# A change to a kernel

A Trainium2 kernel in Tile for eight cores. Each change is traced through the code before it is run; then its result is given, and at the end why.

## The inputs

From the reference program:

~~~python
kernel_name = 'mk_vit_tower_cls_d1_tok_img1024_r4_618f38'
~~~

The reference program's inputs, by name, type and shape, before any split over the cores:

~~~text
x: bfloat16 [32, 3, 96, 96]
cls_tok: bfloat16 [1, 1, 256]
L0_tok_W: bfloat16 [768, 256]
L0_tok_b: bfloat16 [256]
L0_tok_cls_token: bfloat16 [1, 1, 256]
L0_tok_pos_embedding: bfloat16 [1, 37, 256]
L0_tok_gamma: bfloat16 [256]
L0_tok_beta: bfloat16 [256]
L0_attn_Wq: bfloat16 [256, 512]
L0_attn_bq: bfloat16 [512]
L0_attn_Wk: bfloat16 [256, 512]
L0_attn_bk: bfloat16 [512]
L0_attn_Wv: bfloat16 [256, 512]
L0_attn_bv: bfloat16 [512]
L0_attn_Wo: bfloat16 [512, 256]
L0_attn_bo: bfloat16 [256]
L0_attn_alpha: bfloat16 [8, 64]
L0_attn_aug_param: bfloat16 [1, 8, 64]
L0_attn_ln_scale: bfloat16 [256]
L0_attn_ln_bias: bfloat16 [256]
L0_ffn_wg: bfloat16 [256, 8]
L0_ffn_w1: bfloat16 [8, 256, 512]
L0_ffn_w3: bfloat16 [8, 256, 512]
L0_ffn_w2: bfloat16 [8, 512, 256]
~~~

## The kernel

This version passes the check below.

~~~python
import ml_dtypes
import numpy as np
import concourse.bass as bass
from concourse import mybir
BF = mybir.dt.bfloat16
F32 = mybir.dt.float32
ACT = mybir.ActivationFunctionType
ALU = mybir.AluOpType
AX = mybir.AxisListType
NT = 152
NB = 76
S = 38
E = 256
ET = mybir.EngineType
GROUPS = [list(range(8))]
RANK_ACT = (0, 1, 5, 6, 7)
RANK_DVE = (2, 3, 9)
RANK_POOL = (4, 8)
def input_shard_spec():
    return {"x": (("core_a", "core_b", "hbm"), None, None, None)}
def _consts():
    b = np.zeros((128, 3 * 128 + 32 + 16 + 3 * NT), np.float32)
    b[:, 0:128] = np.eye(128) - 1.0 / 256
    b[:, 128:256] = -1.0 / 256
    b[:, 256:384] = 1.0 / 256
    for hc in range(4):
        for p in range(128):
            b[p, 384 + hc * 8 + 2 * hc + p // 64] = 0.125
    for p in range(128):
        b[p, 416 + p % 16] = 1.0
    for t in range(NT):
        pos = t % S
        if pos == 1:
            b[0, 432 + t] = 1.0
        elif pos > 1:
            b[1, 432 + t] = 1.0
        if pos:
            b[2 + pos - 1, 432 + t] = 1.0
        b[0 if pos == 0 else 1, 432 + NT + t] = 1.0
    b[2, 432 + 2 * NT : 432 + 3 * NT] = 2.0
    lim = np.zeros((8, 128, 10), np.float32)
    for r in range(8):
        for p in range(128):
            for c in range(10):
                t = c * 16 + p % 16
                dup = t < NT and t % S < 2
                off = 4 * r + t // S if dup else 0
                eq = 32 if dup else 1
                if c not in RANK_ACT:
                    lim[r, p, c] = 1023.5 - off
                else:
                    lim[r, p, c] = 2 * (1023 - off) - 1216 + eq + 1
    eye = np.eye(128, dtype=np.float32)
    return eye.astype(ml_dtypes.bfloat16), b.astype(ml_dtypes.bfloat16), eye[:NB, :NB].copy(), lim
def kernel(tc, ins, outs):
    nc = tc.nc
    out = outs[0]
    id_np, cb_np, idf_np, lim_np = _consts()
    id_d = nc.inline_tensor(id_np, name="cid")
    cb_d = nc.inline_tensor(cb_np, name="cbf")
    idf_d = nc.inline_tensor(idf_np, name="cidf")
    lim_d = nc.inline_tensor(lim_np, name="clim")
    pid = nc.sync.partition_id()
    def row(v):
        return v.rearrange("(a e) -> a e", a=1)
    with (
        tc.sbuf_pool(name="w", bufs=1) as wp,
        tc.sbuf_pool(name="a", bufs=1) as ap,
    ):
        X = wp.tile([72, 1536], BF, name="X")
        nc.sync.dma_start(X[:], ins["x"].rearrange("b c (h i) w -> (b c h) (i w)", i=16))
        nc.scalar.preload_act_table_set("abs_reciprocal_sqrt_and_small")
        idb = wp.tile([128, 128], BF, name="idb")
        nc.sync.dma_start(idb[:], id_d[:, :])
        W = [wp.tile([128, 3, E], BF, name=f"W{i}") for i in range(2)]
        Wsrc = ins["L0_tok_W"].rearrange("(c i p) e -> p i c e", p=128, i=2)
        for i in range(2):
            nc.sync.dma_start(W[i][:], Wsrc[:, i])
        cb = wp.tile([128, cb_np.shape[1]], BF, name="cb")
        nc.sync.dma_start(cb[:], cb_d[:, :])
        R = wp.tile([39, E], BF, name="R")
        VE = wp.tile([4, E], BF, name="VE")
        VS = wp.tile([2, E], BF, name="VS")
        nc.gpsimd.dma_start(VE[3:4, :], row(ins["L0_tok_gamma"]))
        nc.gpsimd.dma_start(VE[0:1, :], ins["cls_tok"][0, :, :])
        nc.gpsimd.dma_start(VE[1:2, :], row(ins["L0_tok_beta"]))
        nc.gpsimd.dma_start(VE[2:3, :], row(ins["L0_attn_bo"]))
        nc.gpsimd.dma_start(VS[0:1, :], row(ins["L0_attn_ln_scale"]))
        nc.gpsimd.dma_start(VS[1:2, :], row(ins["L0_attn_ln_bias"]))
        nc.sync.dma_start(R[2:39, :], ins["L0_tok_pos_embedding"][0, :, :])
        nc.sync.dma_start(R[0:1, :], ins["L0_tok_cls_token"][0, :, :])
        nc.sync.dma_start(R[1:2, :], row(ins["L0_tok_b"]))
        V = wp.tile([12, 128], BF, name="V")
        bqk = wp.tile([1, 2, 512], BF, name="bqk")
        Wqkv = [wp.tile([128, 2, 512], BF, name="t_" + n) for n in "qkv"]
        Wo = wp.tile([128, 4, E], BF, name="Wo")
        def load_qkv(i):
            nc.sync.dma_start(
                Wqkv[i][:], ins["L0_attn_W" + "qkv"[i]].rearrange("(p k) n -> p k n", k=2)
            )
        nc.sync.dma_start(V[0:4, :], ins["L0_attn_bv"].rearrange("(a p) -> a p", p=128))
        load_qkv(0)
        nc.sync.dma_start(Wo[:], ins["L0_attn_Wo"].rearrange("(k p) e -> p k e", p=128))
        nc.sync.dma_start(V[4:8, :], ins["L0_attn_alpha"].rearrange("(a b) d -> a (b d)", b=2))
        nc.sync.dma_start(
            V[8:12, :], ins["L0_attn_aug_param"].rearrange("o (a b) d -> (o a) (b d)", b=2)
        )
        load_qkv(1)
        for i, n in enumerate(["L0_attn_bq", "L0_attn_bk"]):
            nc.sync.dma_start(bqk[:, i, :], row(ins[n]))
        load_qkv(2)
        wg = wp.tile([128, 2, 8], BF, name="wg")
        nc.sync.dma_start(wg[:], ins["L0_ffn_wg"].rearrange("(p k) n -> p k n", k=2))
        idf = wp.tile([NB, NB], F32, name="idf")
        nc.sync.dma_start(idf[:], idf_d[:, :])
        lim = wp.tile([128, 10], F32, name="lim")
        nc.sync.dma_start(lim[:], lim_d[bass.ds(pid, 1), :, :].rearrange("a p c -> (a p) c"))
        w13 = []
        for e in range(8):
            t = wp.tile([128, 2, 2, 512], BF, name=f"w13_{e}")
            for i, nm in enumerate(("w1", "w3")):
                nc.sync.dma_start(
                    t[:, i], ins["L0_ffn_" + nm][e, :, :].rearrange("(p k) n -> p k n", k=2)
                )
            w13.append(t)
        w2a = wp.tile([128, 8, 4, E], BF, name="w2a")
        w2 = [w2a[:, e] for e in range(8)]
        ident = idb[:]
        cdo = cb[:, 0:256]
        cdiag, coff, cmean = cb[:, 0:128], cb[:, 128:256], cb[:, 256:384]
        ind = cb[:, 384:416].rearrange("p (a b) -> p a b", b=8)
        ejj = cb[:, 416:432]
        psel = cb[0:39, 432 : 432 + NT]
        csel = cb[0:2, 432 + NT : 432 + 2 * NT]
        bsel = cb[0:3, 432 + 2 * NT : 432 + 3 * NT]
        h2 = ap.tile([128, 2, NT], BF, name="h2")
        x3 = ap.tile([128, 2, NT], BF, name="x3")
        mine = ap.tile([128, 160], F32, name="mine")
        every = ap.tile([128, 8, NT], F32, name="every")
        sbc = ap.tile([128, 8, NT], BF, name="sbc")
        own = ap.tile([128, 10], F32, name="own")
        nown = ap.tile([128, 10], F32, name="nown")
        ones = wp.tile([128, 256], BF, name="ones")
        PIECES = ((0, NB), (NB, 26), (NB + 26, 25), (NB + 51, 25))
        fall = [ap.tile([n, 8, E], BF, name=f"fall{b}") for b, (_, n) in enumerate(PIECES)]
        with tc.collective(
            replica_groups=GROUPS, shared_outs=[every[:]] + [f[:] for f in fall], sems=5
        ) as cc:
            with (
                tc.psum_pool(name="psa", bufs=1) as pp,
                tc.manual_schedule(engines={ET.PE, ET.Activation, ET.DVE, ET.Pool}),
            ):
                nc.vector.memset(ones[:], 1.0)
                PTs = wp.tile([128, 6, 4, S], BF, name="PTs")
                nc.vector.memset(PTs[:, :, :, 0:2], 0.0)
                epsc = wp.tile([128, 2], F32, name="epsc")
                nc.vector.memset(epsc[:, 0:1], 1e-5)
                nc.vector.memset(epsc[:, 1:2], 4e-6)
                data0 = wp.tile([128, 4, NT], F32, name="data0")
                nc.vector.memset(data0[:], 1.0)
                nc.vector.memset(data0[:].rearrange("p c (b s) -> p (c b) s", s=S)[:, :, 0:1], 0.0)
                nc.vector.memset(mine[:, NT:160], 0.0)
                spare = pp.tile([128, 512], F32, name="spare")
                first = pp.tile([128, 512], F32, name="first", tag="sm", bufs=2)
                def big(name):
                    return pp.tile([128, 2, NT], F32, name=name, tag="big", bufs=5)
                def warm(n, to=spare):
                    for _ in range(n):
                        nc.tensor.matmul(
                            to[:, 0:256], ones[:, 0:128], ones[:, 0:256], start=True, stop=True,
                            skip_group_check=True,
                        )
                def small(shape, name, dt=F32):
                    return pp.tile(shape, dt, name=name, tag="sm", bufs=2)
                def mm(o, l, r, start, stop=True):
                    nc.tensor.matmul(o, l, r, start=start, stop=stop, skip_group_check=True)
                blk = [slice(0, NB), slice(NB, NT)]
                def pair(name):
                    return [pp.tile([128, 2, NB], F32, name=f"{name}{b}", tag="big", bufs=5) for b in range(2)]
                def rstd(cen, eps, nm, n_warm=3):
                    sqs, vs_, rs = [], [], []
                    for b in range(2):
                        sq = ap.tile([128, 2, NB], BF, name=f"sq{nm}{b}")
                        nc.scalar.activation(sq[:], cen[b][:], ACT.Square)
                        sqs.append(sq)
                    warm(n_warm)
                    for b in range(2):
                        ps = small([128, NB], f"var{nm}{b}")
                        for k in range(2):
                            mm(ps[:], cmean, sqs[b][:, k, :], k == 0, k == 1)
                        vs_.append(ps)
                    for b in range(2):
                        r = ap.tile([128, NB], BF, name=f"rstd{nm}{b}")
                        nc.scalar.activation(
                            r[:], vs_[b][:], ACT.Abs_reciprocal_sqrt, bias=epsc[:, eps : eps + 1]
                        )
                        rs.append(r[:].unsqueeze(1).to_broadcast([128, 2, NB]))
                    return rs
                def normal(dst, cen, rs):
                    for b in range(2):
                        nc.vector.tensor_tensor(dst[:, :, blk[b]], cen[b][:], rs[b], op=ALU.mult)
                def softmax8(src, nm, between):
                    mx = ap.tile([NB, 2], F32, name="mx_" + nm)
                    ex = ap.tile([NB, 2, 8], F32, name="ex_" + nm)
                    sm = ap.tile([NB, 2], F32, name="sm_" + nm)
                    nc.vector.tensor_reduce(mx[:], src, axis=AX.X, op=ALU.max, negate=True)
                    for b in range(2):
                        nc.scalar.activation(
                            ex[:, b, :], src[:, b, :], ACT.Exp, bias=mx[:, b : b + 1],
                            accum_out=sm[:, b : b + 1],
                        )
                    between()
                    return ex, sm
                Xv = X[:].rearrange("p (h i w j) -> p h w i j", h=2, i=8, j=16)
                Xp = [ap.tile([72, 6, 128], BF, name=f"Xp{i}") for i in range(2)]
                for ih in range(2):
                    nc.vector.tensor_copy(Xp[ih][:].rearrange("p w (i j) -> p w i j", j=16), Xv[:, ih])
                pts = []
                warm(2, first)
                warm(10)
                for ih in range(2):
                    pt = pp.tile([128, 6, 72], BF, name=f"pt{ih}", tag="big", bufs=5)
                    pts.append(pt)
                    for w in range(6):
                        nc.tensor.transpose(pt[:, w, :], Xp[ih][:, w, :], ident[0:72, 0:72])
                    for c in range(3):
                        src = pt[:].rearrange("p w (b c h) -> p c b h w", b=4, c=3)[:, c]
                        dst = PTs[:, c * 2 + ih, :, 2:].rearrange("p b (h w) -> p b h w", w=6)
                        if ih:
                            nc.scalar.copy(dst, src)
                        else:
                            nc.vector.tensor_copy(dst, src)
                warm(1)
                PTf = PTs[:].rearrange("p k b s -> p k (b s)")
                px = [pp.tile([128, NT], F32, name=f"px{m}", tag="big", bufs=5) for m in range(2)]
                Rv = R[:].rearrange("p (q k) -> p k q", k=2)
                for ih in range(2):
                    for c in range(3):
                        for m in range(2):
                            mm(
                                px[m][:], W[ih][:, c, :].rearrange("p (q k) -> p k q", k=2)[:, m, :],
                                PTf[:, c * 2 + ih, :], ih == 0 and c == 0, False,
                            )
                for m in range(2):
                    mm(px[m][:], Rv[:, m, :], psel, False)
                xb = ap.tile([128, 2, NT], BF, name="xb")
                nc.vector.tensor_copy(xb[:, 0, :], px[0][:])
                nc.scalar.copy(xb[:, 1, :], px[1][:])
                vps = small([128, 32], "vps", BF)
                for k in range(2):
                    nc.tensor.transpose(
                        vps[:, 4 * k : 4 * k + 4],
                        VE[:].rearrange("r (q k) -> r k q", k=2)[:, k, :], ident[0:4, 0:4],
                    )
                colE = wp.tile([128, 2, 4], F32, name="colE")
                nc.vector.tensor_copy(
                    colE[:], vps[:, 0:8].rearrange("p (k c) -> p k c", k=2)
                )
                cg = wp.tile([128, 2, 256], BF, name="cg")
                cs = wp.tile([128, 2, 256], BF, name="cs")
                for k in range(2):
                    nc.gpsimd.tensor_scalar(
                        cg[:, k, :], cdo, colE[:, k, 3:4], 0.0, op0=ALU.mult, op1=ALU.add
                    )
                rmean = ap.tile([3, 1], F32, name="rmean")
                rc = ap.tile([3, E], BF, name="rc")
                nc.vector.tensor_reduce(rmean[:], VE[0:3, :], axis=AX.X, op=ALU.add)
                nc.vector.tensor_scalar(rmean[:], rmean[:], -1.0 / E, None, op0=ALU.mult)
                nc.vector.tensor_scalar(rc[:], VE[0:3, :], rmean[:], None, op0=ALU.add)
                warm(2)
                cen1 = pair("cen1")
                for b in range(2):
                    for k in range(2):
                        for m in range(2):
                            mm(cen1[b][:, m, :], cdiag if m == k else coff, xb[:, k, blk[b]], k + m == 0, k == 1)
                r1 = rstd(cen1, 0, "1")
                warm(3)
                z = ap.tile([128, 2, NT], BF, name="z")
                normal(z, cen1, r1)
                vps2 = small([128, 32], "vps2", BF)
                nc.tensor.transpose(vps2[:, 0:12], V[:], ident[0:12, 0:12])
                for k in range(2):
                    nc.tensor.transpose(
                        vps2[:, 12 + 2 * k : 14 + 2 * k],
                        VS[:].rearrange("r (q k) -> r k q", k=2)[:, k, :], ident[0:2, 0:2],
                    )
                cols = wp.tile([128, 12], F32, name="cols")
                colS = wp.tile([128, 2, 2], F32, name="colS")
                nc.vector.tensor_copy(cols[:], vps2[:, 0:12])
                nc.vector.tensor_copy(colS[:], vps2[:, 12:16].rearrange("p (k c) -> p k c", k=2))
                cen2 = pair("cen2")
                rcv = rc[:].rearrange("r (q k) -> r k q", k=2)
                for b in range(2):
                    for m in range(2):
                        mm(cen2[b][:, m, :], rcv[0:2, m, :], csel[:, blk[b]], m == 0, False)
                for b in range(2):
                    for k in range(2):
                        for m in range(2):
                            mm(
                                cen2[b][:, m, :], cg[:, k, 0:128] if m == k else cg[:, k, 128:256],
                                z[:, k, blk[b]], False, k == 1,
                            )
                dec = wp.tile([128, 4], F32, name="dec")
                omd = wp.tile([128, 4], F32, name="omd")
                augh = wp.tile([128, 4], F32, name="augh")
                bvo = wp.tile([128, 4], F32, name="bvo")
                tdec = wp.tile([128, 4], F32, name="tdec")
                nc.gpsimd.tensor_scalar(augh[:], cols[:, 8:12], 0.5, 0.0, op0=ALU.mult, op1=ALU.add)
                r2 = rstd(cen2, 0, "2")
                hb = ap.tile([128, 2, NT], BF, name="hb")
                hbias = wp.tile([128, 2, 2], F32, name="hbias")
                nc.vector.tensor_tensor(
                    hbias[:], colE[:, :, 0:2], colS[:, :, 1:2].to_broadcast([128, 2, 2]), op=ALU.add
                )
                for k in range(2):
                    nc.gpsimd.tensor_scalar(
                        hb[:, k, :], z[:, k, :], colE[:, k, 3:4], hbias[:, k, 1:2],
                        op0=ALU.mult, op1=ALU.add,
                    )
                    nc.gpsimd.tensor_copy(
                        hb[:, k, :].rearrange("p (b s) -> p b s", s=S)[:, :, 0],
                        hbias[:, k, 0:1].to_broadcast([128, 4]),
                    )
                nc.scalar.preload_act_table_set("exp_and_others")
                x1 = ap.tile([128, 2, NT], BF, name="x1")
                womean = ap.tile([128, 4], F32, name="womean")
                for hc in range(4):
                    if hc == 3:
                        normal(x1, cen2, r2)
                    nc.vector.tensor_reduce(womean[:, hc : hc + 1], Wo[:, hc, :], axis=AX.X, op=ALU.add)
                nc.vector.tensor_scalar(womean[:], womean[:], -1.0 / E, None, op0=ALU.mult)
                woc = wp.tile([128, 4, E], BF, name="woc")
                qs = ap.tile([128, 4, NT], BF, name="qs")
                vs = ap.tile([128, 4, NT], BF, name="vs")
                qk = ap.tile([128, 4, NT], BF, name="qk")
                def proj(i, j, ps=None):
                    fresh = ps is None
                    if fresh:
                        ps = big(f"qkv{i}{j}")
                    for b in range(2) if i + j == 0 else (None,):
                        cols_ = slice(0, NT) if b is None else blk[b]
                        for m in range(2):
                            for k in range(2):
                                mm(
                                    ps[:, m, cols_], Wqkv[i][:, k, (2 * j + m) * 128 : (2 * j + m + 1) * 128],
                                    x1[:, k, cols_], fresh and k == 0, k == 1,
                                )
                    return ps
                pqk = []
                def decay():
                    nc.scalar.activation(tdec[:], cols[:, 4:8], ACT.Tanh, scale=0.5)
                    nc.gpsimd.tensor_scalar(omd[:], tdec[:], -1.0, 1.0, op0=ALU.mult, op1=ALU.add)
                    nc.gpsimd.tensor_scalar(dec[:], tdec[:], 0.5, 0.5, op0=ALU.mult, op1=ALU.add)
                    nc.gpsimd.tensor_tensor(bvo[:], cols[:, 0:4], omd[:], op=ALU.mult)
                    for hc in range(4):
                        nc.gpsimd.tensor_scalar(
                            data0[:, hc, :], data0[:, hc, :], dec[:, hc : hc + 1], 0.0,
                            op0=ALU.mult, op1=ALU.add,
                        )
                    for hc in range(2, 4):
                        nc.gpsimd.tensor_scalar(
                            woc[:, hc, :], Wo[:, hc, :], 1.0, womean[:, hc : hc + 1], op0=ALU.mult, op1=ALU.add
                        )
                    for k in range(2):
                        nc.gpsimd.tensor_scalar(
                            cs[:, k, :], cdo, colS[:, k, 0:1], 0.0, op0=ALU.mult, op1=ALU.add
                        )
                def bias_qk(i, j):
                    ps = small([128, 2, NT], "qk11") if i and j else big(f"qk{i}{j}")
                    for m in range(2):
                        mm(
                            ps[:, m, :], bqk[:, i, (2 * j + m) * 128 : (2 * j + m + 1) * 128],
                            ones[0:1, 0:NT], m == 0, False,
                        )
                    pqk.append(ps)
                bias_qk(0, 0), bias_qk(1, 0), bias_qk(0, 1), bias_qk(1, 1)
                for j in range(2):
                    pq = proj(0, j, pqk[2 * j])
                    pk = proj(1, j, pqk[2 * j + 1])
                    hc = slice(2 * j, 2 * j + 2)
                    if j == 0:
                        nc.vector.tensor_copy(qs[:, hc, :], pq[:])
                        decay()
                    else:
                        nc.scalar.copy(qs[:, hc, :], pq[:])
                    nc.vector.tensor_tensor(qk[:, hc, :], pk[:], qs[:, hc, :], op=ALU.mult)
                def evict_v(j, pv):
                    for m in range(2):
                        hc = 2 * j + m
                        nc.scalar.activation(
                            vs[:, hc, :], pv[:, m, :], ACT.Identity, bias=bvo[:, hc : hc + 1],
                            scale=omd[:, hc : hc + 1],
                        )
                th = ap.tile([128, 4, NT], BF, name="th")
                pv0 = proj(2, 0)
                evict_v(0, pv0)
                pv1 = proj(2, 1)
                dots = small([NB, 2, 8], "dots")
                for b in range(2):
                    for hc in range(4):
                        mm(
                            dots[:, b, :], qk[:, hc, b * NB : (b + 1) * NB], ind[:, hc, :],
                            hc == 0, hc == 3,
                        )
                for hc in range(2):
                    nc.vector.tensor_scalar(
                        woc[:, hc, :], Wo[:, hc, :], womean[:, hc : hc + 1], None, op0=ALU.add
                    )
                def evict_v1(m):
                    nc.vector.tensor_scalar(
                        vs[:, 2 + m, :], pv1[:, m, :], omd[:, 2 + m : 3 + m], bvo[:, 2 + m : 3 + m],
                        op0=ALU.mult, op1=ALU.add,
                    )
                ex, sm = softmax8(dots[:], "a", lambda: evict_v1(0))
                at = ap.tile([NB, 2, 8], BF, name="at")
                for b in range(2):
                    nc.vector.reciprocal(sm[:, b : b + 1], sm[:, b : b + 1])
                for b in range(2):
                    nc.vector.tensor_scalar(at[:, b, :], ex[:, b, :], sm[:, b : b + 1], None, op0=ALU.mult)
                evict_v1(1)
                wov = woc[:].rearrange("p c (q k) -> p c k q", k=2)
                ao = pair("ao")
                for b in range(2):
                    for m in range(2):
                        mm(ao[b][:, m, :], rcv[:, m, :], bsel[:, blk[b]], m == 0, False)
                def ao_ones(hc):
                    for m in range(2):
                        for b in range(2):
                            mm(ao[b][:, m, :], wov[:, hc, m, :], ones[:, 0:NB], False, False)
                ao_ones(0), ao_ones(1)
                warm(7)
                atbs = []
                for j in range(2):
                    atb = big(f"atb{j}")
                    atbs.append(atb)
                    for hc in (2 * j, 2 * j + 1):
                        for b in range(2):
                            for q in range(2):
                                mm(
                                    atb[64 * q : 64 * q + 64, hc % 2, b * NB : (b + 1) * NB],
                                    at[:, b, 2 * hc + q : 2 * hc + q + 1].to_broadcast([NB, 64]),
                                    ident[0:NB, 0:NB], True,
                                )
                for hc in range(4):
                    nc.scalar.activation(
                        th[:, hc, :], qs[:, hc, :], ACT.Tanh, scale=augh[:, hc : hc + 1]
                    )
                nc.scalar.preload_act_table_set("abs_reciprocal_sqrt_and_small")
                cen4 = pair("cen4")
                ao_ones(2), ao_ones(3)
                for b in range(2):
                    for m in range(2):
                        for k in range(2):
                            mm(cen4[b][:, m, :], cdiag if m == k else coff, hb[:, k, blk[b]], m + k == 0, False)
                for hc in range(4):
                    for m in range(2):
                        for b in range(2):
                            mm(ao[b][:, m, :], wov[:, hc, m, :], th[:, hc, blk[b]], False, False)
                u = ap.tile([128, 4, NT], BF, name="u")
                st_ = ap.tile([128, 4, NT], BF, name="states")
                o = ap.tile([128, 4, NT], BF, name="o")
                def scan(hc):
                    nc.vector.tensor_tensor_scan(
                        st_[:, hc, :], data0[:, hc, :], u[:, hc, :], 0.0, op0=ALU.mult, op1=ALU.add
                    )
                nc.vector.tensor_tensor(u[:, 0:2, :], vs[:, 0:2, :], atbs[0][:], op=ALU.mult)
                nc.vector.tensor_tensor(u[:, 2:4, :], vs[:, 2:4, :], atbs[1][:], op=ALU.mult)
                scan(0)
                scan(1)
                scan(2)
                scan(3)
                for hc in range(4):
                    eng = nc.gpsimd if hc < 2 else nc.vector
                    eng.tensor_tensor(o[:, hc, :], st_[:, hc, :], qs[:, hc, :], op=ALU.mult)
                    if hc < 2:
                        for m in range(2):
                            for b in range(2):
                                mm(ao[b][:, m, :], wov[:, hc, m, :], o[:, hc, blk[b]], False, False)
                for b in range(2):
                    for hc in (2, 3):
                        for m in range(2):
                            mm(ao[b][:, m, :], wov[:, hc, m, :], o[:, hc, blk[b]], False, hc == 3)
                r3 = rstd(ao, 1, "3", 2)
                t3 = ap.tile([128, 2, NT], BF, name="t3")
                warm(5)
                normal(t3, ao, r3)
                for b in range(2):
                    for k in range(2):
                        for m in range(2):
                            mm(
                                cen4[b][:, m, :], cs[:, k, 0:128] if m == k else cs[:, k, 128:256],
                                t3[:, k, blk[b]], False, k == 1,
                            )
                for k in range(2):
                    nc.vector.scalar_tensor_tensor(
                        h2[:, k, :], t3[:, k, :], colS[:, k, 0:1], hb[:, k, :],
                        op0=ALU.mult, op1=ALU.add,
                    )
                r4 = rstd(cen4, 0, "4")
                nc.scalar.preload_act_table_set("exp_and_others")
                normal(x3, cen4, r4)
                warm(7)
            g_all = ap.tile([128, 8, 4, NT], BF, name="g_all")
            cnt = ap.tile([128, 10], F32, name="cnt")
            evf = every[:].rearrange("p r t -> p (r t)")
            with (
                tc.psum_pool(name="psf", bufs=1, reuse_waits="tile") as pf,
                tc.manual_schedule(engines={ET.PE, ET.Activation, ET.DVE, ET.Pool}),
            ):
                half = {}
                xs = []
                def W(e, parts=(0, 1)):
                    half.setdefault(e, [None, None, None])
                    for i in parts:
                        ps = pf.tile([128, 2, 512], F32, name="p", tag="p", bufs=3)
                        wv = w13[e][:, i].rearrange("p k (q m) -> p k m q", m=4)
                        for m in range(4):
                            for k in range(2):
                                nc.tensor.matmul(
                                    ps[:, m // 2, (m % 2) * NT : (m % 2 + 1) * NT], wv[:, k, m, :],
                                    (x3 if e == 0 and i == 1 else xs[e])[:, k, :], start=(k == 0), stop=(k == 1),
                                )
                        half[e][i] = ps[:, :, 0 : 2 * NT]
                lg = pf.tile([NB, 2, 8], F32, name="lg", tag="mp", bufs=1)
                for b in range(2):
                    for k in range(2):
                        mm(lg[:, b, :], x3[:, k, b * NB : (b + 1) * NB], wg[:, k, :], k == 0, k == 1)
                ex, sm = softmax8(lg[:], "e", lambda: None)
                sp3 = pf.tile([128, 2, 512], F32, name="sps3", tag="p", bufs=3)
                sp12 = pf.tile([128, 2, 512], F32, name="sps12", tag="p", bufs=3)
                W(0, (1,))
                nc.scalar.preload_act_table_set("silu_and_others")
                screp = ap.tile([NB, 2, 8, 16], F32, name="screp")
                scb = ap.tile([NB, 2, 8], BF, name="scb")
                for b in range(2):
                    nc.vector.reciprocal(sm[:, b : b + 1], sm[:, b : b + 1])
                    nc.vector.tensor_scalar(
                        screp[:, b], ex[:, b, :].unsqueeze(2).to_broadcast([NB, 8, 16]), sm[:, b : b + 1], None,
                        op0=ALU.mult,
                    )
                nc.gpsimd.tensor_tensor(
                    scb[:], ex[:], sm[:].unsqueeze(2).to_broadcast([NB, 2, 8]), op=ALU.mult
                )
                for b in range(2):
                    scT = pf.tile([128, NB], F32, name=f"scT{b}", tag=("y", "mp")[b], bufs=1)
                    nc.tensor.transpose(
                        scT[:],
                        screp[:, b, :, :].rearrange("t e j -> t (e j)"), idf[:],
                    )
                    nc.vector.tensor_copy(mine[:, b * NB : (b + 1) * NB], scT[:])
                sp0 = pf.tile([128, 512], F32, name="sps0", tag="y", bufs=1)
                spss = [
                    t[:, 0 : 2 * NT].rearrange("p (i t) -> p i t", i=2)
                    for t in (sp0[:], sp12[:, 0], sp12[:, 1], sp3[:, 0])
                ]
                for g in (0, 3, 1, 2):
                    sps = spss[g]
                    for i in range(2):
                        for b in range(2):
                            mm(
                                sps[:, i, b * NB : (b + 1) * NB],
                                scb[:, b, 2 * g + i : 2 * g + i + 1].to_broadcast([NB, 128]),
                                ident[0:NB, 0:NB], True,
                            )
                for e in range(2):
                    t = ap.tile([128, 2, NT], BF, name=f"xs{e}")
                    nc.vector.tensor_tensor(
                        t[:], x3[:], spss[0][:, e, :].unsqueeze(1).to_broadcast([128, 2, NT]), op=ALU.mult
                    )
                    xs.append(t)
                for g in (3, 1, 2):
                    nc.scalar.copy(sbc[:, 2 * g : 2 * g + 2, :], spss[g])
                nc.scalar.copy(sbc[:, 0, :], spss[0][:, 0, :])
                pick = ap.tile([128, 10, 16], F32, name="pick")
                nc.vector.tensor_tensor(
                    pick[:], mine[:].rearrange("p (c j) -> p c j", j=16),
                    ejj.unsqueeze(1).to_broadcast([128, 10, 16]), op=ALU.mult,
                )
                nc.vector.tensor_reduce(own[:], pick[:], axis=AX.X, op=ALU.add)
                nc.vector.tensor_scalar(nown[:], own[:], -1.0, None, op0=ALU.mult)
                inc = cc.remote_dma_broadcast_einops(
                    every[:], mine[:, 0:NT], remote_sem=cc.sems[0], repeat="R p f -> S p R f"
                )
                nc.gpsimd.tensor_copy(w2a[0:1, :, 0, 0], mine[0:1, 0:8])
                for e in range(8):
                    nc.sync.dma_start(w2[e], ins["L0_ffn_w2"][e, :, :].rearrange("(p k) n -> p k n", k=4))
                cc.wait_inc(cc.sems[0], inc, acquire=[every[:]])
                def rank_column(c):
                    where = "a" if c in RANK_ACT else "d" if c in RANK_DVE else "p"
                    junk = ap.tile([128, 8 * NT], BF, name="junk", tag="junk" + where, bufs=3 if where == "p" else 2)
                    if where == "a":
                        nc.scalar.activation(
                            junk[:], evf, ACT.Sign, bias=nown[:, c : c + 1], accum_out=cnt[:, c : c + 1]
                        )
                    elif where == "d":
                        nc.vector.tensor_scalar(
                            junk[:], evf, own[:, c : c + 1], None, op0=ALU.is_gt, op1=ALU.add,
                            accum_out=cnt[:, c : c + 1],
                        )
                    else:
                        nc.gpsimd.tensor_scalar(
                            junk[:], evf, own[:, c : c + 1], None, op0=ALU.is_gt
                        )
                    return junk
                def fold(ps, i, junk):
                    for r in range(8):
                        nc.tensor.matmul(
                            ps[:, i, :], ident, junk[:, r * NT : (r + 1) * NT],
                            start=(r == 0 and i == 0), stop=(r == 7), skip_group_check=True,
                        )
                def scale(e, eng=nc.vector):
                    t = ap.tile([128, 2, NT], BF, name=f"xs{e}")
                    eng.tensor_tensor(
                        t[:], x3[:], sbc[:, e, :].unsqueeze(1).to_broadcast([128, 2, NT]), op=ALU.mult
                    )
                    xs.append(t)
                scale(2)
                scale(3, nc.gpsimd)
                scale(4, nc.gpsimd)
                scale(5)
                pjunk = [rank_column(c) for c in RANK_POOL]
                rd, ra = list(RANK_DVE), list(RANK_ACT)
                kept = ap.tile([128, 10], BF, name="kept")
                msk = ap.tile([128, 8, 160], BF, name="msk")
                mview = msk[:].rearrange("p e (c j) -> p c e j", j=16)
                folds = {}
                def pool_count(i, reduce=True):
                    ps = pf.tile([128, NT], F32, name=f"fold{i}", tag="y", bufs=1)
                    for r in range(8):
                        nc.tensor.matmul(
                            ps[:], ident, pjunk[i][:, r * NT : (r + 1) * NT], start=(r == 0), stop=(r == 7)
                        )
                    folds[i] = ps
                    if reduce:
                        pool_reduce(i)
                def pool_reduce(i):
                    c = RANK_POOL[i]
                    nc.vector.tensor_reduce(cnt[:, c : c + 1], folds[i][:], axis=AX.X, op=ALU.add)
                def keep(b):
                    c0 = 5 * b
                    nc.vector.tensor_tensor(
                        kept[:, c0 : c0 + 5], cnt[:, c0 : c0 + 5], lim[:, c0 : c0 + 5], op=ALU.is_lt
                    )
                def mask(b):
                    c0 = 5 * b
                    mp = pf.tile([128, 5, 8, 16], BF, name=f"mask{b}", tag="mp", bufs=1)
                    for i in range(5):
                        nc.tensor.transpose(
                            mp[:, i].rearrange("p e j -> p (e j)"),
                            kept[:, c0 + i : c0 + i + 1].to_broadcast([128, 128]), ident,
                        )
                    nc.scalar.copy(mview[:, c0 : c0 + 5], mp[:])
                def rank_part(c, part):
                    lo, hi = part * 4 * NT, (part + 1) * 4 * NT
                    junk = ap.tile([128, 4 * NT], BF, name="junkh", tag="junkh", bufs=2)
                    nc.vector.tensor_scalar(
                        junk[:], evf[:, lo:hi], own[:, c : c + 1], cnt[:, c : c + 1] if part else None,
                        op0=ALU.is_gt, op1=ALU.add, accum_out=cnt[:, c : c + 1],
                    )
                def rank_act():
                    rank_column(ra.pop(0))
                def rank_dve():
                    rank_column(rd.pop(0))
                def mask_scores(b):
                    c = slice(80 * b, min(80 * b + 80, NT))
                    nc.vector.tensor_tensor(msk[:, 0, c], msk[:, 0, c], sbc[:, 0, c], op=ALU.mult)
                ys = [None, None]
                def masked(b, e, eng=nc.vector):
                    t0 = b * NB
                    eng.tensor_tensor(
                        g_all[:, e, :, t0 : t0 + NB], g_all[:, e, :, t0 : t0 + NB],
                        msk[:, e, t0 : t0 + NB].unsqueeze(1).to_broadcast([128, 4, NB]), op=ALU.mult,
                    )
                def second(b, e, ds=(0, 1)):
                    t0 = b * NB
                    if e == 0:
                        if b:
                            ys[b] = [
                                pf.tile([128, NB], F32, name=f"y{b}{d}", tag="p", bufs=3)[:] for d in range(2)
                            ]
                        else:
                            y = pf.tile([128, 2, NB], F32, name=f"y{b}", tag="y", bufs=1)
                            ys[b] = [y[:, d, :] for d in range(2)]
                            ys.append(y)
                    w2v = w2[e].rearrange("p m (q k) -> p m k q", k=2)
                    for d in ds:
                        for m in range(4):
                            nc.tensor.matmul(
                                ys[b][d], w2v[:, m, d, :], g_all[:, e, m, t0 : t0 + NB],
                                start=(e == 0 and m == 0 and (d == 0 or b == 1)), stop=(e == 7 and m == 3),
                                skip_group_check=True,
                            )
                def SL(e):
                    sl = ap.tile([128, 2, 2 * NT], BF, name="sl", tag="sl", bufs=3)
                    nc.scalar.activation(sl[:], half[e][0], ACT.Silu)
                    half[e][2] = sl
                def G(e):
                    nc.vector.tensor_tensor(
                        g_all[:, e].rearrange("p (a b) t -> p a (b t)", a=2), half[e][2][:], half[e][1], op=ALU.mult
                    )
                def kept_scores():
                    nc.vector.tensor_tensor(sbc[:, 7, 0:80], sbc[:, 7, 0:80], msk[:, 7, 0:80], op=ALU.mult)
                outv = out.rearrange("(r q) s e -> (q s) r e", r=8)
                fin = [ap.tile([NB, E], BF, name=f"fin{b}") for b in range(2)]
                def residual(b, ds=(0, 1)):
                    t0 = b * NB
                    f = ap.tile([128, len(ds), NB], BF, name=f"f{b}{ds[0]}")
                    if b:
                        nc.vector.tensor_tensor(f[:, 0, :], ys[b][ds[0]], h2[:, ds[0], t0 : t0 + NB], op=ALU.add)
                    else:
                        nc.vector.tensor_tensor(f[:], ys[2][:], h2[:, :, t0 : t0 + NB], op=ALU.add)
                    return f
                def turn(b, f, ds=(0, 1)):
                    yt = pf.tile([NB, len(ds), 128], BF, name=f"yt{b}{ds[0]}", tag="y" if b and ds[0] == 0 else "mp", bufs=1)
                    for i in range(len(ds)):
                        nc.tensor.transpose(yt[:, i, :], f[:, i, :], ident)
                    nc.scalar.copy(
                        fin[b][:].rearrange("t (q k) -> t k q", k=2)[:, ds[0] : ds[-1] + 1], yt[:]
                    )
                def send(b):
                    t0 = b * NB
                    incs = []
                    for i, (p0, n) in enumerate(PIECES):
                        if p0 // NB == b:
                            incs.append((i, cc.remote_dma_broadcast_einops(
                                fall[i][:], fin[b][p0 - t0 : p0 - t0 + n, :], remote_sem=cc.sems[1 + i],
                                repeat="R p e -> S p R e",
                            )))
                    if b:
                        nc.scalar.dma_start(outv[0:NB], fall[0][:])
                    for i, inc in incs:
                        cc.wait_inc(cc.sems[1 + i], inc, acquire=[fall[i][:]])
                        if b:
                            nc.sync.dma_start(outv[PIECES[i][0] : PIECES[i][0] + PIECES[i][1]], fall[i][:])
                P = nc.gpsimd
                W(0, (0,)), SL(0), G(0)
                W(1), SL(1), G(1), rank_dve()
                rank_act()
                W(2), SL(2), G(2), rank_part(3, 0)
                rank_act()
                W(3), SL(3), G(3), rank_part(3, 1)
                pool_count(0), keep(0)
                rank_act()
                scale(6, P)
                W(4), SL(4), G(4)
                W(5), SL(5), G(5), rank_part(9, 0)
                mask(0)
                pool_count(1, False)
                masked(0, 2, P)
                pool_reduce(1)
                kept_scores(), mask_scores(0), masked(0, 0), masked(0, 1), scale(7, P)
                rank_act()
                W(6), SL(6), rank_part(9, 1), masked(0, 3)
                masked(0, 4, P), masked(0, 5, P)
                G(6)
                rank_act()
                for e in range(3):
                    second(0, e)
                W(7), SL(7), keep(1), masked(0, 6), G(7)
                mask(1)
                for e in range(3, 8):
                    second(0, e)
                mask_scores(1)
                for e in range(4):
                    masked(1, e)
                second(1, 0), second(1, 1)
                f0 = residual(0)
                for e in range(4, 8):
                    masked(1, e)
                turn(0, f0)
                send(0)
                for e in range(2, 4):
                    second(1, e)
                for e in range(4, 8):
                    second(1, e, (0,))
                fa = residual(1, (0,))
                for e in range(4, 8):
                    second(1, e, (1,))
                turn(1, fa, (0,))
                turn(1, residual(1, (1,)), (1,))
                send(1)
~~~

## The check

Each version is built for the chip and then run in the instruction-level simulator with its race detector on. The run must end, and the outputs must be finite and agree with the reference within bounds. A version can fail by a data race, a semaphore race, a deadlock, NaN or inf, wrong values, a read of memory that it has not written, or a refusal by the build. The simulator fills memory that was never written with NaN and refuses most reads of bytes that still belong to an earlier tile. Tile gives a tile its slot at its first write; tiles of one tag take their slots in the order in which the code first writes them, while other ready work may be reordered; a deadlock over slots is found when the kernel is built. The race detector takes semaphore waits and drains, with what follows from them, as order. Queue order serves between TensorE's matmuls and transposes, except in the row-tile case below; on another engine it does not order a compute instruction's write after an earlier compute instruction's read, whatever the distance. It also counts as data races, when nothing orders them, two engines on one PSUM bank and 32-partition quadrant, reads included; two matmuls from different row tiles of one tiling mode into one bank and quadrant; and two Pool instructions in which different Q7 cores both read or both write the same 16 partitions, the cores being counted from each operand's start partition. A wait on an engine's compute instruction covers its earlier compute instructions. Most reads of SBUF or PSUM bytes last written under another tensor's name are refused, padding included.

## Change 1, to the kernel above

~~~diff
--- before.py
+++ after.py
@@ -396,11 +396,11 @@
                 evict_v(0, pv0)
                 pv1 = proj(2, 1)
                 dots = small([NB, 2, 8], "dots")
-                for b in range(2):
-                    for hc in range(4):
+                for hc in range(4):
+                    for b in range(2):
                         mm(
                             dots[:, b, :], qk[:, hc, b * NB : (b + 1) * NB], ind[:, hc, :],
-                            hc == 0, hc == 3,
+                            hc + b == 0, hc == 3,
                         )
                 for hc in range(2):
                     nc.vector.tensor_scalar(
@@ -428,7 +428,7 @@
                         for b in range(2):
                             mm(ao[b][:, m, :], wov[:, hc, m, :], ones[:, 0:NB], False, False)
                 ao_ones(0), ao_ones(1)
-                warm(7)
+                warm(5)
                 atbs = []
                 for j in range(2):
                     atb = big(f"atb{j}")
@@ -530,22 +530,17 @@
                 sp12 = pf.tile([128, 2, 512], F32, name="sps12", tag="p", bufs=3)
                 W(0, (1,))
                 nc.scalar.preload_act_table_set("silu_and_others")
-                screp = ap.tile([NB, 2, 8, 16], F32, name="screp")
+                scn = ap.tile([NB, 2, 8], F32, name="scn")
                 scb = ap.tile([NB, 2, 8], BF, name="scb")
                 for b in range(2):
                     nc.vector.reciprocal(sm[:, b : b + 1], sm[:, b : b + 1])
-                    nc.vector.tensor_scalar(
-                        screp[:, b], ex[:, b, :].unsqueeze(2).to_broadcast([NB, 8, 16]), sm[:, b : b + 1], None,
-                        op0=ALU.mult,
-                    )
-                nc.gpsimd.tensor_tensor(
-                    scb[:], ex[:], sm[:].unsqueeze(2).to_broadcast([NB, 2, 8]), op=ALU.mult
-                )
+                    nc.vector.tensor_scalar(scn[:, b, :], ex[:, b, :], sm[:, b : b + 1], None, op0=ALU.mult)
+                nc.vector.tensor_copy(scb[:], scn[:])
                 for b in range(2):
                     scT = pf.tile([128, NB], F32, name=f"scT{b}", tag=("y", "mp")[b], bufs=1)
                     nc.tensor.transpose(
                         scT[:],
-                        screp[:, b, :, :].rearrange("t e j -> t (e j)"), idf[:],
+                        scn[:, b, :].unsqueeze(2).to_broadcast([NB, 8, 16]), idf[:],
                     )
                     nc.vector.tensor_copy(mine[:, b * NB : (b + 1) * NB], scT[:])
                 sp0 = pf.tile([128, 512], F32, name="sps0", tag="y", bufs=1)
~~~

### Trace

1. The hunks in order.
   - `dots` loop: `hc` becomes the outer loop and `b` the inner. The start flag changes from `hc == 0` to `hc + b == 0`. This is one PSUM tile, tag "sm", [76, 2, 8] fp32.
   - `warm(7)` becomes `warm(5)`: two fewer matmuls into `spare`.
   - Router scores: `screp` [76, 2, 8, 16] fp32 is replaced by `scn` [76, 2, 8] fp32. `scb` moves from a Pool multiply to a DVE copy of `scn`. The transposes into `scT0` (tag "y") and `scT1` (tag "mp") read `scn[:, b, :]` broadcast to [76, 8, 16].

2. `dots` bits. The tile takes 64 bytes per partition inside one bank. Columns 0..7 belong to b = 0 and 8..15 to b = 1. The output has 76 partitions, so quadrants 0, 1 and 2 are touched. First trip, hc = 0, b = 0: start is true, so the written-bits of the whole bank over those three quadrants are cleared and columns 0..7 are overwritten and set. Second trip, hc = 0, b = 1: start is false.
   Question: does it add onto old bytes in columns 8..15? The bits there were cleared one instruction earlier and nothing has set them since, so the product overwrites. The Trainium skill's PSUM page gives this idiom: `first_mm` only on the first matmul in the bank and quadrant, with groups on disjoint columns. The columns here are disjoint.

3. Would the old flag have been harmful in the new order? With `hc == 0` kept, the b = 1 start would have cleared the bits of columns 0..7, and hc = 1, b = 0 would then have overwritten its partial sum. The new flag is true only once, so this does not happen. Middle trip, hc = 2, b = 0: the bits of columns 0..7 are set, so it adds. Last trip, hc = 3, b = 1: it adds and stop is true. Each half receives four products. Both halves share K = 128 rows, so there is one row tile, and TensorE writes land in issue order.

4. Inputs of `dots`. `qk[:, hc, ...]` for hc 0..1 is written by the j = 0 multiply and hc 2..3 by j = 1, both earlier in the code. The reader is `softmax8(dots[:], "a", ...)`, which comes after all eight matmuls, and its first read is the `tensor_reduce` over the full tile. The PE stream gains no wait that depends on something behind it.

5. `warm(5)`. `warm` writes `to=spare` columns 0..255 from `ones`. No line reads `spare`, and every warm matmul has start true. Neither a semaphore nor a tag depends on the count. It is timing only.

6. `scn` writes. For b = 0 the reciprocal replaces `sm[:, 0:1]`, then `scn[:, 0, :] = ex[:, 0, :] * sm[:, 0:1]`; b = 1 fills the other eight columns. Together the two writes cover all 16 fp32 values on 76 partitions. The scalar operand is [76, 1] fp32, and all operands are in SBUF starting at partition 0. Each dependency from the reciprocal to the multiply is between tracked tiles, and Tile supplies its semaphore; same-engine read-after-write on DVE needs one, as the skill's Vector page warns.

7. `scb`. `nc.vector.tensor_copy(scb[:], scn[:])` follows both writes and casts fp32 to bf16, which is legal SBUF to SBUF. Its value is ex times 1/sum rounded once to fp32 and then to bf16, the same product as the Pool multiply gave. The readers are the `mm` calls with `scb[:, b, 2*g+i : 2*g+i+1].to_broadcast([NB, 128])`, later in the code. The removed Pool instruction read `ex` and `sm` and wrote `scb`. Its waits on DVE and ACT go with it, and the next Pool compute instruction, `nc.gpsimd.tensor_copy(w2a[0:1, :, 0, 0], mine[0:1, 0:8])`, has its own dependency on `mine`.

8. The transpose operand. `scn[:, b, :].unsqueeze(2).to_broadcast([NB, 8, 16])` has dim 0 stepping partitions, then 8 at step 1 and 16 at step 0, which is 128 elements per partition. Partitions come from dim 0 alone, as the skill's SBUF page requires. Output row 16e + j receives column e, the same order as the old `"t e j -> t (e j)"`.
   Question: may the stationary operand have two free dims? The skill describes an operand as a start address plus `step_elem`/`num_elem` pairs in a 4-D layout, so the encoding has room. Step 0 on a stationary operand already occurs with `kept[...].to_broadcast([128, 128])` and `at[...].to_broadcast([NB, 64])`. What is new is only the unflattened shape, since [8, 16] with step 0 inside cannot merge into one step. Whether the builder's transpose compares ranks or counts elements is not printed, so no refusal can be derived from the visible lines.

9. The transpose's other operands. `scT` is [128, 76] fp32, the input is fp32 and the identity `idf` is [76, 76] fp32, so the dtypes agree and 304 bytes fit one bank. Fp32 weights get no fast weight load, so no chunk step limit applies. The matmul loads fp32 weights itself.

10. Slots and banks. `scT0` is the first user of "y". `scT1` takes "mp" after `lg`, whose last readers are softmax8's two Exp activations. `sp0` takes "y" after `scT0` is copied to `mine`. On DVE the order is now scn b0, scn b1, the copy to `scb`, then the `mine` copies. PE's transposes need only `scn`, so no cycle arises. `scn` is a fresh name, and SBUF use falls by 960 bytes per partition.

11. Values downstream. `mine` holds the same fp32 products repeated 16 times, since a transpose passes its data through. `pick`, `own` and the rank counts compare these same bits on every core, so ties behave as before.

12. Weighing. The `dots` flags are consistent with the bank clear, and the new score path has one writer and clear order. The riskiest new access is the 3-D fp32 broadcast as a transpose input. It is closed as far as shown by its 128 elements per partition matching the 128 output rows, with partitions in dim 0. A build refusal over rank remains the chief alternative. The forecast is a pass.

Verdict before the run: it passes the check (chance of passing: 75 in 100).

### Result

The version was refused by the build.

~~~text
AssertionError: matmul: the stationary operand (lhsT) lowers to [[16, 76], [1, 8], [0, 16]], which must be a [K, M] pattern with exactly one free dimension (got 3 dims including the partition dim); slice or rearrange lhsT so its free dims merge (the compiler back end: "RHS AP can only have one free dimension")
~~~

## Trying a fix

The message rejects a stationary operand lowered to [[16, 76], [1, 8], [0, 16]]: 76 partitions stepping a 16-element row, then two free dims. That is `scn[:, b, :].unsqueeze(2).to_broadcast([NB, 8, 16])` in the `scT` transpose. Eight scores at step 1, each repeated 16 times at step 0, cannot merge into one stepped dim. The former `screp` held the copies in memory, so its 8 x 16 flattened to 128 at step 1. A repair that keeps this transpose must store the repeats before it. Swapping the two dims would still leave two, and changing the output order would break `ejj`. An expanded DVE copy keeps compact `scn`, and `scb` without its Pool multiply. The broadcasts of `at`, `scb` and `kept` start from one column, hence have one free dim; they need no change.

~~~diff
--- before.py
+++ after.py
@@ -532,8 +532,10 @@
                 nc.scalar.preload_act_table_set("silu_and_others")
                 scn = ap.tile([NB, 2, 8], F32, name="scn")
+                screp = ap.tile([NB, 2, 8, 16], F32, name="screp")
                 scb = ap.tile([NB, 2, 8], BF, name="scb")
                 for b in range(2):
                     nc.vector.reciprocal(sm[:, b : b + 1], sm[:, b : b + 1])
                     nc.vector.tensor_scalar(scn[:, b, :], ex[:, b, :], sm[:, b : b + 1], None, op0=ALU.mult)
+                    nc.vector.tensor_copy(screp[:, b], scn[:, b, :].unsqueeze(2).to_broadcast([NB, 8, 16]))
                 nc.vector.tensor_copy(scb[:], scn[:])
                 for b in range(2):
@@ -541,5 +543,5 @@
                     nc.tensor.transpose(
                         scT[:],
-                        scn[:, b, :].unsqueeze(2).to_broadcast([NB, 8, 16]), idf[:],
+                        screp[:, b, :, :].rearrange("t e j -> t (e j)"), idf[:],
                     )
                     nc.vector.tensor_copy(mine[:, b * NB : (b + 1) * NB], scT[:])
~~~

Each transpose now reads 128 contiguous fp32 values per partition, the flattened form of the passing version, so the refusal goes. The copies precede the transposes and depend only on `scn`, so no wait cycle arises. `screp` has its earlier size, and `scn` adds 64 bytes of data per partition. The values are unchanged fp32 products. What remains is a fault that the build had hidden, chiefly in the reordered `dots` group, whose single bank clear looks sound. Chance of passing: 92 in 100.

The patched version passed the check.

The run confirms that the stored repeat satisfies the build and that the other hunks, `dots` included, pass with it, though none was tested alone; the patched version was not run on a chip. The patch cures the fault. It gives up the 960-byte saving, since `screp` returns beside `scn`, and adds two DVE copies. Alternatively, the multiply could fill `screp` directly and `scb` could read one of its 16 copies.

## Why change 1 failed

Two free dims, each of count above 1, merge only if the outer step equals the inner step times the inner count. Here that product is 0 × 16 = 0, not the outer step. The rule that lhsT must have exactly one free dimension comes from the message. Before the change, `screp` protected these lines: its inner run had step 1 and count 16, so its outer step of 16 satisfied the merge.

On a chip. The build refuses this version, so no program exists and nothing reaches a chip.

The trace in hindsight. Step 8 went wrong. It reached the exact pattern, argued from the general 4-D operand layout that "the encoding has room", and let that stand even after noting that the shape "cannot merge into one step". That layout is no permission for a stationary operand.

The printed code pointed the other way. The operands cited as precedent each have one free dim. The weight views such as `w13[e][:, i].rearrange("p k (q m) -> p k m q", m=4)` are indexed down to one free dim before use. The removed code also paid for a materialised `screp` and a flattening `rearrange`. These are strong hints; the rule itself is in the message.

Step 8 also looked in the wrong place, at whether transpose "compares ranks or counts elements"; the check is on the lowered lhsT. Step 12 named this as the riskiest access, yet called it closed by an element count. The `dots` reasoning of steps 2 and 3 stands: the patched version keeps that change and passes.

To carry over. When a change replaces a materialised repeat with a broadcast view as a transpose or matmul lhsT, write out its [step, count] pairs and check that the free dims merge into one; matching element counts do not show this.
